# A change to a kernel

A Trainium2 kernel in raw Bass. Each change is traced through the code before it is run; then its result is given, and at the end why.

## The inputs

From the reference program:

~~~python
kernel_name = 'mk_gnn_ffn_d1_gnn_r8_6b59af'
~~~

The reference program's inputs, by name, type and shape:

~~~text
x: float32 [1250, 512]
src: int32 [20000]
dst: int32 [20000]
L0_gnn_Wq: float32 [512, 2048]
L0_gnn_bq: float32 [2048]
L0_gnn_Wk: float32 [512, 2048]
L0_gnn_bk: float32 [2048]
L0_gnn_Wv: float32 [512, 2048]
L0_gnn_bv: float32 [2048]
L0_gnn_Wskip: float32 [512, 2048]
L0_gnn_bskip: float32 [2048]
L0_gnn_Wlin: float32 [2048, 512]
L0_gnn_blin: float32 [512]
L0_gnn_gamma: float32 [512]
L0_gnn_beta: float32 [512]
L0_ffn_and_w1: float32 [160, 160]
L0_ffn_and_b1: float32 [160]
L0_ffn_and_w2: float32 [160, 160]
L0_ffn_and_b2: float32 [160]
L0_ffn_or_w1: float32 [160, 160]
L0_ffn_or_b1: float32 [160]
L0_ffn_or_w2: float32 [160, 160]
L0_ffn_or_b2: float32 [160]
L0_ffn_xor_w1: float32 [160, 160]
L0_ffn_xor_b1: float32 [160]
L0_ffn_xor_w2: float32 [160, 160]
L0_ffn_xor_b2: float32 [160]
~~~

## The kernel

This version passes the check below. Parts that the changes do not touch are left out, as marked.

~~~python
from contextlib import ExitStack
import numpy as np
import concourse.bass as bass
from concourse import mybir
F32 = mybir.dt.float32
F32R = mybir.dt.float32r
BF16 = mybir.dt.bfloat16
F16 = mybir.dt.float16
I32 = mybir.dt.int32
U16 = mybir.dt.uint16
U8 = mybir.dt.uint8
ALU = mybir.AluOpType
ACT = mybir.ActivationFunctionType
AX_X = mybir.AxisListType.X
N = 1250
E = 20000
D = 512
H = 4
P = 128
R = 125
NT = N // R
ET = E // R
KC = D // P
GT = 2
GC = GT * R
NG = NT // GT
RESULTS = 3
RING = 6
MARGIN = 2
SCALE = 1.0 / float(np.sqrt(D))
MASKED = 1.0e30
EPS = 1e-5
BANK = 512
HID = 160
FEAT = 6
ROUND = 12582912.0
LO_HI_OUT = 80
G_PROD, M_PROD, K_PROD = range(3)
LAST_G = 3 * (H - 1)
COLS = [(0, 512), (512, 512), (1024, N - 1024)]
PLANES = 3
NP = -(-N // PLANES)
PT_GROUPS = [(0, 4), (4, 4), (8, 2)]
def window(d):
    share = ET // NT
    return range(max(0, share * d - MARGIN), min(ET, share * (d + 1) + MARGIN))
def part(d, i):
    w = window(d)
    return w[len(w) * i // KC:len(w) * (i + 1) // KC]
def operands(p):
    h, kind = divmod(p, 3)
    return [5 * h + 2 * kind + i for i in range(2 if kind < K_PROD else 1)]
def graph_layer(nc, x, src, dst, weights, bias_cols, blin, gamma, beta, mlp_w1, mlp_w2, mlp_b2, out):
    mats = nc.dram_tensor("products", [2 * H, P, 2, KC, D], F32).ap()
    with ExitStack() as ctx:
        at = [(nc.sbuf_base + 63) // 64 * 64]
        sizes = {F32: 4, F32R: 4, I32: 4, BF16: 2, F16: 2, U16: 2}
        def put(name, shape, dt):
            t = nc.alloc_sbuf_tensor_at(name, shape, dt, offset=at[0])
            at[0] += (int(np.prod(shape[1:])) * sizes[dt] + 31) // 32 * 32
            return t
        def sem(name):
            return ctx.enter_context(nc.semaphore(name))
        xT = [put(f"xT_{s}", [P, KC, N], F32R) for s in ("hi", "lo")]
        count = put("count", [P, NT, PLANES * NP + 1], U16)
        acc = put("acc", [P, NT, D], F32)
# ... lines 67 to 100 left out
        prod = [prod_parts[:, s] for s in range(2)]
        onehot_src = [put(f"onehot_src{i}", [P, N if i == 0 else NP + 1], BF16) for i in range(RING)]
        onehot_dst = [put(f"onehot_dst{i}", [P, R], BF16) for i in range(RING)]
        node_id = put("node_id", [P, N], F16)
# ... lines 105 to 122 left out
        tail_at = at[0]
        mbuf = put("mbuf", [P, 2, KC, D], F32R)
        gbuf = put("gbuf", [P, 2, KC, D], F32R)
        tT = [put(f"tT{i}", [P, 2, KC, GC], F32R) for i in range(2)]
# ... lines 127 to 146 left out
        ps_s = ctx.enter_context(nc.psum_tensor("ps_s", [P, 3 * BANK], F32))
        ps_t = ctx.enter_context(nc.psum_tensor("ps_t", [P, 2, BANK], F32))
        ps_o = ctx.enter_context(nc.psum_tensor("ps_o", [P, BANK], F32))
        ps_r = ctx.enter_context(nc.psum_tensor("ps_r", [P, 2, BANK], F32))
        wbank = [ps_t[:, 0, :], ps_t[:, 1, :], ps_o[:, :], ps_r[:, 0, :]]
        ps_brow = ps_r[0:4, 1, :]
        ps_uv = ps_s[0:2 * H, BANK:3 * BANK].rearrange("p (a n) -> p a n", a=2)
        ps_uvT = [ps_s[:, BANK * (1 + a):BANK * (1 + a) + KC * 2 * H] for a in range(2)]
        ps_bcast = [ps_s[0:R, 2 * BANK:3 * BANK], ps_r[0:R, 1, :]]
        ps_cd = ps_s[0:R, 0:NT * 2 * H].rearrange("p (t s h) -> p t h s", s=2, h=H)
        ps_cc = ps_s[0:R, NT * 2 * H:NT * 2 * H + H]
# ... lines 158 to 183 left out
        count_final = sem("count_final")
        rot_done, rot_hi, rot_free = sem("rot_done"), sem("rot_hi"), sem("rot_free")
        scores_done, mask_ready, top_ready, shift_ready, nbias_ready, exp_done, prob_ready, zcl_ready = (
            sem("scores_done"), sem("mask_ready"), sem("top_ready"), sem("shift_ready"),
            sem("nbias_ready"), sem("exp_done"), sem("prob_ready"), sem("zcl_ready"))
        zinv_ready = sem("zinv_ready")
        pt_done, pt_hi, pt_free = sem("pt_done"), sem("pt_hi"), sem("pt_free")
        out_ps, acc_ready = sem("out_ps"), sem("acc_ready")
        tail_step = sem("tail_step")
        h_var, h_rstd, h_norm, h_res = sem("h_var"), sem("h_rstd"), sem("h_norm"), sem("h_res")
        z_var, z_rstd, z_norm = sem("z_var"), sem("z_rstd"), sem("z_norm")
        feat_ready, featT_ready, z_final, o_ready = (sem("feat_ready"), sem("featT_ready"), sem("z_final"),
                                                     sem("o_ready"))
        block = ctx.enter_context(nc.Block())
        def last_use(n):
            h, m = divmod(n, 5)
            return 3 * h + (0, 0, 1, 2, 2)[m]
        fill = {}
        for last in (False, True):
            c = NT
            for k in range(NT + 6):
                if last and 0 <= k - 5 < NT:
                    fill[last, "hid", k - 5] = c
                    c += 2
                if k % 2 and k < NT - 1:
                    fill[last, "t", k] = c
                    c += 2
                if last and 0 <= k - 4 < NT:
                    fill[last, "feat", k - 4] = c
                    c += 1
        def side_fills(last, k):
            if k % 2 and k < NT - 1:
                return [(fill[last, "t", k] + half, k // 2 + 1, half) for half in range(2)]
            if not last and k in (NT, NT + 1):
                return [(8 + k, 0, k - NT)]
            return []
        def g0_row(h):
            return g0[:, bass.ds(h, 1), :].rearrange("p h k -> p (h k)")
        def g0_col(h, c):
            return g0[:, bass.ds(h, 1), c]
        def cd_col(h, d):
            return cd[0:R, d, bass.ds(h, 1)]
        def rot(h, local):
            return 2 + 20 * h + local
        @block.sync
        def _(sp):
            sp.dma_start(edge_i[0:R, 0, :], src).then_inc(edges_in, 16)
            sp.dma_start(edge_i[0:R, 1, :], dst).then_inc(edges_in, 16)
            for n in range(5 * H):
                if n >= 2:
                    sp.wait_ge(split_ready[n % 2], n // 2)
                sp.dma_start(stage[n % 2][:], weights[n % 5][n // 5]).then_inc(stage_in[n % 2], 16)
                if n == 1:
                    sp.dma_start(bcol[:], bias_cols).then_inc(bias_in, 16)
                    sp.dma_start(acc[0:R, :, :], x.rearrange("(t p) n -> p t n", p=R)).then_inc(x_in, 16)
                    sp.dma_start(srow_bc[0:R, :], blin.partition_broadcast(R)).then_inc(bias_in, 16)
            sp.wait_ge(prod_done, 12 * H)
            for i in range(KC):
                sp.wait_ge(prod_out[i], 32 * H)
            sp.dma_start(gbuf[:].bitcast(F32), mats[0]).then_inc(g_in, 16)
            sp.dma_start(mbuf[:].bitcast(F32), mats[1]).then_inc(m_in, 16)
            with sp.Fori(0, H - 1) as h:
                sp.wait_ge(rot_done, rot(h, 10))
                sp.dma_start(mbuf[:].bitcast(F32), mats[bass.ds(2 * h + 3, 1)][0]).then_inc(m_in, 16)
                sp.wait_ge(rot_done, rot(h, 18))
                sp.dma_start(gbuf[:].bitcast(F32), mats[bass.ds(2 * h + 2, 1)][0]).then_inc(g_in, 16)
            sp.wait_ge(rot_done, rot(H - 1, 10))
            sp.dma_start(gamma_bc[0:R, :], gamma.partition_broadcast(R)).then_inc(tail_in, 16)
            sp.dma_start(beta_bc[0:R, :], beta.partition_broadcast(R)).then_inc(tail_in, 16)
            sp.dma_start(w2_bc[0:R, :], mlp_w2.partition_broadcast(R)).then_inc(tail_in, 16)
            sp.dma_start(b2_bc[0:R, :], mlp_b2.partition_broadcast(R)).then_inc(tail_in, 16)
            for i in range(3):
                sp.dma_start(w1_raw[FEAT * i:FEAT * i + FEAT, :], mlp_w1).then_inc(tail_in, 16)
            for t in range(NT + 4):
                if t < NT:
                    if t >= 1:
                        sp.wait_ge(h_res, t)
                    sp.dma_start(xres[0:R, :], x[R * t:R * t + R, :]).then_inc(xres_in, 16)
                if t >= 4:
                    done = t - 4
                    sp.wait_ge(o_ready, done + 1)
                    sp.dma_start(out[R * done:R * done + R, :],
                                 acc[0:R, done, :]).then_inc(out_done, 16)
            sp.wait_ge(out_done, 16 * NT)
        @block.gpsimd
        def _(pool):
# ... lines 270 to 277 left out
            pool.wait_ge(pool_step, 6)
            nc.gpsimd.affine_select(out=ident[:], in_=ident[:], compare_op=ALU.not_equal, fill=1.0, base=0,
                                    pattern=[[-1, P]], channel_multiplier=1).then_inc(consts_ready, 1)
            nc.gpsimd.iota(bits_w[0:R, :], [[0, 4], [-1, 16]], base=16, channel_multiplier=0,
                           allow_small_or_imprecise_dtypes=True).then_inc(consts_ready, 1)
            nc.gpsimd.iota(nib_id[0:R, :], [[1, 16]], base=int(ROUND), channel_multiplier=0,
                           allow_small_or_imprecise_dtypes=True).then_inc(consts_ready, 1)
            nc.gpsimd.affine_select(out=sel[:, 0, :], in_=sel[:, 0, :], compare_op=ALU.is_ge, fill=1.0,
                                    base=-2, pattern=[[0, R]], channel_multiplier=1).then_inc(consts_ready, 1)
            nc.gpsimd.affine_select(out=sel[:, 1, :], in_=sel[:, 1, :], compare_op=ALU.is_ge, fill=1.0,
                                    base=1, pattern=[[0, R]], channel_multiplier=-1).then_inc(consts_ready, 1)
            def store_product(p, i):
                pool.wait_ge(prod_free, 4 * p + i + 1)
                pool.dma_start(mats[2 * (p // 3) + p % 3, :, :, i],
                               prod_parts[:, :, i, :].bitcast(F32)).then_inc(prod_out[i], 16)
            def split_lo(p):
                for n in operands(p):
                    if n % 2:
                        pool.wait_ge(hi_ready[1], n // 2 + 1)
                        nc.gpsimd.tensor_tensor(opnd[n % 4][1][:], stage[1][:], opnd[n % 4][0][:].bitcast(F32),
                                                ALU.subtract).then_inc(split_ready[1], 1)
            steps = [6]
            def link(ins):
                steps[0] += 1
                ins.then_inc(pool_step, 1)
                pool.wait_ge(pool_step, steps[0])
            def factors(t, ready):
                link(nc.gpsimd.tensor_scalar(veps[0:R, t], mv[0:R, t, 1], EPS, None, ALU.add))
                link(nc.gpsimd.tensor_tensor(rstd[0:R, t], veps[0:R, t], eps_pow[0:R, t], ALU.pow))
                link(nc.gpsimd.tensor_tensor(nmr[0:R, t], mv[0:R, t, 0], rstd[0:R, t], ALU.mult))
                nc.gpsimd.tensor_scalar(nmr[0:R, t], nmr[0:R, t], -1.0, None, ALU.mult).then_inc(ready, 1)
# ... lines 309 to 320 left out
            for base, way in ((-FEAT, 1), (2 * FEAT - 1, -1)):
                link(nc.gpsimd.affine_select(out=row_mask[:, 0:1], in_=row_mask[:, 0:1], compare_op=ALU.is_ge,
                                             fill=0.0, base=base, pattern=[[0, 1]], channel_multiplier=way))
            nc.gpsimd.tensor_scalar(row_mask[:, 1:2], row_mask[:, 0:1], -1.0, 1.0, ALU.mult,
                                    ALU.add).then_inc(rows_marked, 1)
# ... lines 326 to 345 left out
        def _(act):
            def split_hi(p, odd):
                for n in operands(p):
                    if n % 2 == odd:
                        act.wait_ge(stage_in[odd], 16 * (n // 2 + 1))
                        if n >= 4:
                            act.wait_ge(prod_done, 4 * last_use(n - 4) + 4)
                        nc.scalar.activation(opnd[n % 4][0][:], stage[odd][:], ACT.Copy).then_inc(hi_ready[odd], 1)
            def save_counts(d):
                act.wait_ge(onehot_used, sum(len(window(t)) for t in range(d + 1)))
                if d:
                    act.wait_ge(count_saved, (PLANES + 1) * d)
                nc.scalar.activation(packed[0:R, 0:NP], ps_s[0:R, 0:NP], ACT.Copy).then_inc(packed_ready, 1)
                act.wait_ge(packed_ready, d + 1)
                planes = packed[0:R, 0:NP].bitcast(U8).rearrange("p (n b) -> p b n", b=4)
                for b in range(PLANES + 1):
                    to = count[0:R, d, NP * b:NP * b + NP] if b < PLANES else onehot_src[0][0:R, NP + 1:2 * NP + 1]
                    nc.scalar.activation(to, planes[:, b, :], ACT.Copy,
                                         accum_out=planesum[0:R, d, b:b + 1]).then_inc(count_saved, 1)
            act.wait_ge(consts_ready, 1)
            nc.scalar.activation(ident_r[:], ident[:], ACT.Copy).then_inc(consts_ready, 1)
            def save_product_hi(p, i):
                h, kind = divmod(p, 3)
                if kind == K_PROD:
                    if h == H - 1:
                        act.wait_ge(prod_free, 4 * p + i + 1)
                        act.wait_ge(prod_out[i], 32 * H)
                        nc.scalar.activation(prod[0][:, i, :], acc[:, i, :], ACT.Copy).then_inc(prod_hi, 1)
                    return
                act.wait_ge(prod_done, 4 * p + i + 1)
                if p:
                    act.wait_ge(prod_out[i], 16 * (2 * h + kind))
                nc.scalar.activation(prod[0][:, i, :], wbank[i], ACT.Copy).then_inc(prod_hi, 1)
            split_hi(0, 0)
            split_hi(0, 1)
            save_counts(0)
            for p in range(3 * H):
                for i in range(KC):
                    save_product_hi(p, i)
                    if i < 2 and p + 1 < 3 * H:
                        split_hi(p + 1, 1 - i)
                    if p == 1:
                        act.wait_ge(ln_rstd, 1)
                        for t in range(NT * i // KC, NT * (i + 1) // KC):
                            nc.scalar.activation(acc[0:R, t, :], acc[0:R, t, :], ACT.Identity,
                                                 scale=rstd[0:R, t:t + 1],
                                                 bias=nmr[0:R, t:t + 1]).then_inc(xn_ready, 1)
                if p + 1 < NT:
                    save_counts(p + 1)
                if p == 1:
                    for t in range(NT):
                        act.wait_ge(xt_done, t + 1)
                        nc.scalar.activation(xT[0][:, :, R * t:R * t + R],
                                             wbank[t % 4][:, 0:KC * R].rearrange("p (k r) -> p k r", k=KC),
                                             ACT.Copy).then_inc(xt_hi, 1)
            def mask(d):
                nc.scalar.activation(maskb[0:R, :], count[0:R, d, 0:N], ACT.Relu, scale=-MASKED,
                                     bias=big[0:R, 0:1]).then_inc(mask_ready, 1)
            def rotating_hi(h, local, kind, a):
                r = rot(h, local)
                act.wait_ge(rot_done, r + 1)
                if kind == "y":
                    nc.scalar.activation(y[0:R, 0, a, :], ps_r[0:R, local % 2, :], ACT.Copy).then_inc(rot_hi, 1)
                    return
                g, half = a
                for j in range(2):
                    c = 2 * half + j
                    ins = nc.scalar.activation(tT[g % 2][:, 0, c, :], ps_r[:, local % 2, GC * j:GC * j + GC],
                                               ACT.Identity, bias=g0_now[:, c:c + 1])
                ins.then_inc(rot_hi, 1)
            def pt_high(h, d, groups):
                for j in groups:
                    a, w = PT_GROUPS[j]
                    m = 3 * (NT * h + d) + j
                    act.wait_ge(pt_done, m + 1)
                    nc.scalar.activation(pT[d % 2][0:R, 0, a:a + w, :],
                                         ps_t[0:R, (3 * d + j) % 2, 0:w * R].rearrange("p (k r) -> p k r", k=w),
                                         ACT.Copy).then_inc(pt_hi, 1)
            def tail(k):
                if 0 <= k - 2 < NT:
                    t = k - 2
                    act.wait_ge(h_rstd, t + 1)
                    normed(acc[0:R, t, :], t, h_norm)
            def tail_result(k):
                if 0 <= k - 4 < NT:
                    t = k - 4
                    act.wait_ge(z_rstd, t + 1)
                    if t >= RESULTS:
                        act.wait_ge(o_ready, t - RESULTS + 1)
                    normed(xz[t % RESULTS][0:R, :], t, z_norm)
            def normed(dst, t, ready):
                nc.scalar.activation(dst, acc[0:R, t, :], ACT.Identity, scale=rstd[0:R, t:t + 1],
                                     bias=nmr[0:R, t:t + 1]).then_inc(ready, 1)
            def take_g0(h):
                nc.scalar.activation(g0_now[:], g0_row(h), ACT.Copy).then_inc(g0_taken, 1)
                act.wait_ge(g0_taken, h + 1)
            act.wait_ge(g0_ready, 1)
            take_g0(0)
            for half in range(2):
                rotating_hi(0, half - 2, "t", (0, half))
            act.wait_ge(count_final, 1)
            mask(0)
            def head(h, last):
                for t in range(NT):
                    rotating_hi(h, t, "y", t)
                for d in range(NT + 4 if last else NT + 2):
                    n = NT * h + d
                    if last:
                        tail_result(d)
                    if 0 <= d - 2 < NT:
                        pt_high(h, d - 2, [2])
                    if d < NT:
                        act.wait_ge(nbias_ready, n + 1)
                        nc.scalar.activation(prob[d % 2][0:R, :], prob[d % 2][0:R, :], ACT.Exp, scale=SCALE,
                                             bias=nbias[0:R, d:d + 1]).then_inc(exp_done, 1)
                        if not (last and d == NT - 1):
                            act.wait_ge(top_ready, n + 2)
                            mask((d + 1) % NT)
                    if not last and d == NT:
                        take_g0(h + 1)
                    for local, g, half in side_fills(last, d):
                        rotating_hi(h, local, "t", (g, half))
                    if 0 <= d - 1 < NT:
                        pt_high(h, d - 1, [0, 1])
                    if last:
                        tail(d)
            with act.Fori(0, H - 1) as h:
                head(h, False)
            head(H - 1, True)
        @block.vector
        def _(dve):
            steps = [0]
            def link(ins):
                steps[0] += 1
                ins.then_inc(dve_step, 1)
                dve.wait_ge(dve_step, steps[0])
            def split_lo(p):
                for n in operands(p):
                    if n % 2 == 0:
                        dve.wait_ge(hi_ready[0], n // 2 + 1)
                        nc.vector.tensor_tensor(opnd[n % 4][1][:], stage[0][:], opnd[n % 4][0][:].bitcast(F32),
                                                ALU.subtract).then_inc(split_ready[0], 1)
            made = [0]
            def onehots(d, some):
                for t in some:
                    i = made[0]
                    if i >= RING:
                        dve.wait_ge(onehot_used, i - RING + 1)
                    nc.vector.tensor_scalar(onehot_src[i % RING][0:R, 0:NP], node_id[0:R, 0:NP],
                                            edge_p[0:R, 0, t:t + 1], edge_p[0:R, 1, t:t + 1],
                                            ALU.is_equal, ALU.mult)
                    nc.vector.tensor_scalar(onehot_dst[i % RING][0:R, :], node_id[0:R, R * d:R * d + R],
                                            edge_f[0:R, 1, t:t + 1], None, ALU.is_equal).then_inc(onehot_ready, 1)
                    made[0] += 1
            def skip_lo(i):
                dve.wait_ge(prod_hi, 8 * H + i + 1)
                nc.vector.tensor_tensor(prod[1][:, i, :], acc[:, i, :], prod[0][:, i, :].bitcast(F32),
                                        ALU.subtract).then_inc(ksplit_ready, 1)
            def save_product(p, some):
                h, kind = divmod(p, 3)
                for i in some:
                    dve.wait_ge(prod_done, 4 * p + i + 1)
                    if kind == K_PROD:
                        a = acc[:, i, :]
                        if h == 0:
                            ins = nc.vector.tensor_copy(a, wbank[i])
                        else:
                            ins = nc.vector.tensor_tensor(a, wbank[i], a, ALU.add)
                        ins.then_inc(prod_free, 1)
                        continue
                    dve.wait_ge(prod_hi, 4 * (2 * h + kind) + i + 1)
                    ins = nc.vector.tensor_tensor(prod[1][:, i, :], wbank[i], prod[0][:, i, :].bitcast(F32),
                                                  ALU.subtract)
# ... lines 519 to 538 left out
            for b in range(4):
                if b < 2:
# ... lines 541 to 543 left out
                    both = bcol[:, b, :].rearrange("p (h k) -> p h k", h=H)
                else:
                    hi, lo, both = bpart[:, :, 2 * b - 4], bpart[:, :, 2 * b - 3], bcol[:, b, :]
                link(nc.vector.tensor_copy(hi, both))
# ... lines 548 to 551 left out
            for p in range(3 * H):
# ... lines 553 to 594 left out
                if p == 1:
                    for t in range(NT):
                        dve.wait_ge(xt_hi, t + 1)
                        nc.vector.tensor_tensor(xT[1][:, :, R * t:R * t + R],
                                                wbank[t % 4][:, 0:KC * R].rearrange("p (k r) -> p k r", k=KC),
                                                xT[0][:, :, R * t:R * t + R].bitcast(F32),
                                                ALU.subtract).then_inc(xt_free, 1)
            dve.wait_ge(cd_done, 1)
# ... lines 603 to 625 left out
                    def rows_again(t):
                        nc.vector.tensor_scalar(onehot_src[0][0:R, :], node_id[0:R, :],
                                                edge_f[0:R, 0, bass.ds(t, 1)], None, ALU.is_equal)
                        nc.vector.tensor_scalar(onehot_dst[0][0:R, :], node_id[0:R, R * d:R * d + R],
                                                edge_f[0:R, 1, bass.ds(t, 1)], None,
                                                ALU.is_equal).then_inc(again_ready, 1)
# ... lines 632 to 634 left out
                        rows_again(t)
                    dve.wait_ge(again_used, ET * (d + 1))
                    nc.vector.tensor_reduce(rowsum[0:R, d:d + 1], ps_s[0:R, 0:N], AX_X, ALU.add)
                    nc.vector.tensor_copy(count[0:R, d, 0:N], ps_s[0:R, 0:N]).then_inc(again_saved, 1)
                dve.wait_ge(again_saved, NT)
            nc.vector.tensor_scalar(has[0:R, :], rowsum[0:R, :], 0.0, None, ALU.is_gt).then_inc(count_final, 1)
            dve.wait_ge(bcast_saved, 2)
            dve.wait_ge(count_final, 1)
            for t in range(NT):
                dve.wait_ge(skip_done, t + 1)
                bank = ps_o[0:R, :] if t % 2 == 0 else ps_r[0:R, 0, :]
                nc.vector.scalar_tensor_tensor(out=acc[0:R, t, :], in0=vrow_bc[0:R, :], scalar=has[0:R, t:t + 1],
                                               in1=bank, op0=ALU.mult, op1=ALU.add).then_inc(skip_free, 1)
                dve.wait_ge(skip_free, t + 1)
                nc.vector.tensor_tensor(acc[0:R, t, :], acc[0:R, t, :], srow_bc[0:R, :],
                                        ALU.add).then_inc(acc_ready, 1)
            def rotating_lo(h, local, kind, a, last=False):
                highs = local if kind == "y" or not last else NT + 2 * (a[0] - 1) + a[1]
                dve.wait_ge(rot_hi, rot(h, highs) + 1)
                if kind == "y":
                    nc.vector.tensor_tensor(y[0:R, 1, a, :], ps_r[0:R, local % 2, :],
                                            y[0:R, 0, a, :].bitcast(F32), ALU.subtract).then_inc(rot_free, 1)
                    return
                g, half, head = a
                for j in range(2):
                    c = 2 * half + j
                    ins = nc.vector.scalar_tensor_tensor(
                        out=tT[g % 2][:, 1, c, :], in0=ps_r[:, local % 2, GC * j:GC * j + GC],
                        scalar=g0_col(head, c), in1=tT[g % 2][:, 0, c, :].bitcast(F32),
                        op0=ALU.add, op1=ALU.subtract)
                ins.then_inc(rot_free, 1)
            def pt_low(h, d, groups):
                for j in groups:
                    a, w = PT_GROUPS[j]
                    m = 3 * (NT * h + d) + j
                    dve.wait_ge(pt_hi, m + 1)
                    nc.vector.tensor_tensor(pT[d % 2][0:R, 1, a:a + w, :],
                                            ps_t[0:R, (3 * d + j) % 2, 0:w * R].rearrange("p (k r) -> p k r", k=w),
                                            pT[d % 2][0:R, 0, a:a + w, :].bitcast(F32),
                                            ALU.subtract).then_inc(pt_free, 1)
            def add_out(h, d):
                n = NT * h + d
                dve.wait_ge(out_ps, n + 1)
                dve.wait_ge(zinv_ready, n + 1)
                nc.vector.scalar_tensor_tensor(out=acc[0:R, d, :], in0=ps_o[0:R, :], scalar=zinv[0:R, d:d + 1],
                                               in1=acc[0:R, d, :], op0=ALU.mult, op1=ALU.add).then_inc(acc_ready, 1)
            tails = [0]
            def chain(ins):
                tails[0] += 1
                ins.then_inc(tail_step, 1)
                dve.wait_ge(tail_step, tails[0])
            def moments(t, src, ready):
                chain(nc.vector.bn_stats(stats[0:R, t, :], src))
                nc.vector.bn_aggr(mv[0:R, t, :], stats[0:R, t, :]).then_inc(ready, 1)
# ... lines 689 to 699 left out
            s_gate = [small[0:R, 98 + i:99 + i] for i in range(2)]
            def split_w1():
                dve.wait_ge(tail_in, 7 * 16)
                dve.wait_ge(rows_marked, 1)
                chain(nc.vector.tensor_copy(w1_parts[:], w1_raw))
                chain(nc.vector.tensor_tensor(w1_raw, w1_raw, w1_parts[:].bitcast(F32), ALU.subtract))
                chain(nc.vector.tensor_scalar(w1_parts[:], w1_parts[:].bitcast(F32), row_mask[:, 1:2], None, ALU.mult))
                nc.vector.scalar_tensor_tensor(out=w1_parts[:], in0=w1_raw, scalar=row_mask[:, 0:1],
                                               in1=w1_parts[:].bitcast(F32), op0=ALU.mult,
                                               op1=ALU.add).then_inc(w1_ready, 1)
# ... lines 710 to 740 left out
            def feat_copy(t):
                local = fill[True, "feat", t]
                dve.wait_ge(rot_done, rot(H - 1, local) + 1)
                nc.vector.tensor_copy(featT[:], ps_r[0:3 * FEAT, local % 2, 0:2 * R].rearrange(
                    "p (r n) -> p r n", r=2)).then_inc(rot_free, 1)
            def results(t):
                z = xz[t % RESULTS]
                local = fill[True, "hid", t]
                for r in range(2):
                    dve.wait_ge(rot_done, rot(H - 1, local + r) + 1)
                    hid = ps_r[0:R, (local + r) % 2, 0:3 * HID]
                    for o in range(3):
                        h_o = hid[:, HID * o:HID * o + HID]
                        ins = nc.vector.scalar_tensor_tensor(out=h_o, in0=h_o, scalar=0.0,
                                                             in1=w2_bc[0:R, HID * o:HID * o + HID], op0=ALU.max,
                                                             op1=ALU.mult, accum_out=s_y[:, r, o:o + 1])
                    ins.then_inc(rot_free, 1)
                dve.wait_ge(rot_free, rot(H - 1, local + 1) + 1)
                chain(nc.vector.tensor_tensor(s_y, s_y, b2_bc[0:R, :].unsqueeze(1).broadcast_to([R, 2, 3]),
                                              ALU.add))
# ... lines 761 to 765 left out
                    ins = nc.vector.tensor_scalar(s_one[:, r, :], nib_id[0:R, :], s_sel[:, r:r + 1],
                                                  s_gate[t % 2], ALU.is_equal, ALU.mult)
                chain(ins)
                o = z[0:R, LO_HI_OUT:LO_HI_OUT + 32]
                nc.vector.tensor_tensor(o, o, hot, ALU.add).then_inc(z_final, 1)
            def tail(k):
                if 0 <= k - 4 < NT:
                    feat_copy(k - 4)
                if 0 <= k - 2 < NT:
                    dve.wait_ge(acc_ready, NT * H + k - 1)
                    moments(k - 2, acc[0:R, k - 2, :], h_var)
                if 0 <= k - 3 < NT:
                    dve.wait_ge(h_res, k - 2)
                    moments(k - 3, acc[0:R, k - 3, :], z_var)
            for half in range(2):
                rotating_lo(0, half - 2, "t", (0, half, 0))
            def head(h, last):
                for t in range(NT):
                    rotating_lo(h, t, "y", t, last)
                if last:
                    split_w1()
                for d in range(NT + 6 if last else NT + 2):
                    n = NT * h + d
                    if 0 <= d - 2 < NT:
                        pt_low(h, d - 2, [2])
                    if last and 0 <= d - 5 < NT:
                        results(d - 5)
                    if last and 0 <= d - 4 < NT:
                        features(d - 4)
                    if d < NT:
                        dve.wait_ge(scores_done, n + 1)
                        dve.wait_ge(mask_ready, n + 1)
                        nc.vector.memset(total[:], 0.0)
                        nc.vector.tensor_tensor_reduce(prob[d % 2][0:R, :], ps_s[0:R, 0:N], maskb[0:R, :], 1.0,
                                                       -0.1 * MASKED, ALU.subtract, ALU.max,
                                                       top[0:R, d:d + 1]).then_inc(top_ready, 1)
                        dve.wait_ge(top_ready, n + 2)
                        nc.vector.tensor_tensor(shift[0:R, d:d + 1], top[0:R, d:d + 1], cd_col(h, d),
                                                ALU.add).then_inc(shift_ready, 1)
                        dve.wait_ge(shift_ready, n + 1)
                        nc.vector.tensor_scalar(nbias[0:R, d:d + 1], cd_col(h, d), shift[0:R, d:d + 1],
                                                SCALE, ALU.subtract, ALU.mult).then_inc(nbias_ready, 1)
                    for local, g, half in side_fills(last, d):
                        rotating_lo(h, local, "t", (g, half, h if g else h + 1), last)
                    if d < NT:
                        dve.wait_ge(exp_done, n + 1)
                        nc.vector.tensor_tensor_reduce(prob[d % 2][0:R, :], prob[d % 2][0:R, :],
                                                       count[0:R, d, 0:N], 1.0, 0.0, ALU.mult, ALU.add,
                                                       zsum[0:R, d:d + 1]).then_inc(prob_ready, 1)
                        dve.wait_ge(prob_ready, n + 1)
                        nc.vector.tensor_scalar(zcl[0:R, d:d + 1], zsum[0:R, d:d + 1], 1.0e-30, None,
                                                ALU.max).then_inc(zcl_ready, 1)
                        dve.wait_ge(zcl_ready, n + 1)
                        nc.vector.reciprocal(zinv[0:R, d:d + 1], zcl[0:R, d:d + 1]).then_inc(zinv_ready, 1)
                    if 2 <= d < NT + 2:
                        add_out(h, d - 2)
                    if 0 <= d - 1 < NT:
                        pt_low(h, d - 1, [0, 1])
                    if last:
                        tail(d)
            with dve.Fori(0, H - 1) as h:
                head(h, False)
            head(H - 1, True)
        @block.tensor
        def _(pe):
            def mm3(out_, a, b, start, stop):
                nc.tensor.matmul(out_, a[0], b[0], start=start, stop=False)
                nc.tensor.matmul(out_, a[0], b[1], start=False, stop=False)
                return nc.tensor.matmul(out_, a[1], b[0], start=False, stop=stop)
            def product(p):
                h, kind = divmod(p, 3)
                for n in operands(p):
                    pe.wait_ge(split_ready[n % 2], n // 2 + 1)
                left = opnd[(5 * h + (0, 2, 4)[kind]) % 4]
                right = opnd[(5 * h + (1, 3, 3)[kind]) % 4]
                for i in range(KC):
                    if p:
                        pe.wait_ge(prod_free, 4 * (p - 1) + i + 1)
# ... lines 844 to 847 left out
                    for k in range(KC):
                        if h == 0 and kind != G_PROD and k == KC - 1:
                            for kk in range(KC):
                                for s in range(2):
                                    nc.tensor.matmul(o[:, P * kk:P * kk + P], left[s][:, kk, cols], ident_r[:],
                                                     start=False, stop=False)
                        ins = mm3(o, [left[s][:, k, cols] for s in range(2)], [right[s][:, k, :] for s in range(2)],
                                  k == 0, k == KC - 1)
                    ins.then_inc(prod_done, 1)
                    if i == 0 and kind == G_PROD:
                        uv_parts(h, left, right)
                    if i == 0 and kind == K_PROD:
                        bias_rows(h, right)
                    if p + 1 < NT:
# ... lines 862 to 864 left out
            def uv_parts(h, wq, wk):
                if h == 0:
                    pe.wait_ge(bias_parts, 1)
                for a, (w, b) in enumerate(((wq, 1), (wk, 0))):
                    for k in range(KC):
                        at = 2 * H * (KC * h + k)
                        for s in range(2):
                            ins = nc.tensor.matmul(ps_uv[:, a, :], bpad[:, b, at:at + 2 * H], w[s][:, k, :],
                                                   start=(h == 0 and k == 0 and s == 0),
                                                   stop=(h == H - 1 and k == KC - 1 and s == 1))
                if h == H - 1:
                    ins.then_inc(uv_done, 1)
            def bias_rows(h, wlin):
                for k in range(KC):
                    w = bpart[:, KC * h + k, :]
                    nc.tensor.matmul(ps_brow, w, wlin[0][:, k, :], start=(h == 0 and k == 0), stop=False)
                    if h == 0:
                        nc.tensor.matmul(ps_brow[:, P * k:P * k + P], w, ident_r[:], start=False, stop=False)
                    ins = nc.tensor.matmul(ps_brow, w, wlin[1][:, k, :], start=False,
                                           stop=(h == H - 1 and k == KC - 1))
                if h == H - 1:
                    ins.then_inc(brow_done, 1)
            def cd_by_rows():
                pe.wait_ge(g0_ready, 1)
                for c, w in COLS:
                    for k in range(KC):
                        for s in range(2):
                            ins = nc.tensor.matmul(ps_s[0:2 * H, c:c + w],
                                                   u_parts[:, k, :, :].rearrange("p s h -> p (s h)"),
                                                   xT[s][:, k, c:c + w], start=(k == 0 and s == 0),
                                                   stop=(k == KC - 1 and s == 1))
                ins.then_inc(cd_rows_done, 1)
            used = [0]
            def count_part(d, i):
                if d and i == 0:
                    pe.wait_ge(packed_ready, d)
                for t in part(d, i):
                    n = used[0]
                    pe.wait_ge(onehot_ready, n + 1)
                    nc.tensor.matmul(ps_s[0:R, 0:NP], onehot_dst[n % RING][0:R, :], onehot_src[n % RING][0:R, 0:NP],
                                     start=(t == window(d)[0]),
                                     stop=(t == window(d)[-1])).then_inc(onehot_used, 1)
                    used[0] += 1
# ... lines 908 to 910 left out
            for p in range(3 * H):
# ... lines 912 to 919 left out
                if p == 1:
                    for t in range(NT):
                        if t < 4:
                            pe.wait_ge(prod_free, 4 + t + 1)
                        else:
                            pe.wait_ge(xt_free, t - 3)
                        pe.wait_ge(xn_ready, t + 1)
# ... lines 927 to 941 left out
            def skip_tile(t):
                if t >= 2:
                    pe.wait_ge(skip_free, t - 1)
                o = ps_o[0:R, :] if t % 2 == 0 else ps_r[0:R, 0, :]
                for k in range(KC):
                    ins = mm3(o, [xT[s][:, k, R * t:R * t + R] for s in range(2)], [prod[s][:, k, :] for s in range(2)],
                              k == 0, k == KC - 1)
                ins.then_inc(skip_done, 1)
# ... lines 950 to 955 left out
            with pe.If(missed > 0):
                pe.wait_ge(bcast_saved, 2)
                for d in range(NT):
                    if d:
                        pe.wait_ge(again_saved, d)
                    def step(t, start, stop):
                        pe.wait_ge(again_ready, ET * d + t + 1)
                        for c, w in COLS:
                            ins = nc.tensor.matmul(ps_s[0:R, c:c + w], onehot_dst[0][0:R, :],
                                                   onehot_src[0][0:R, c:c + w], start=start, stop=stop)
                        ins.then_inc(again_used, 1)
                    step(0, True, False)
                    with pe.Fori(1, ET - 1) as t:
                        step(t, False, False)
                    step(ET - 1, False, True)
            for t in range(2, NT):
                skip_tile(t)
            def score_side(h, local, half, g, first=False):
                r = rot(h, local)
                if not first:
                    pe.wait_ge(rot_free, r - 1)
                for j in range(2):
                    c = 2 * half + j
                    for k in range(KC):
                        ins = mm3(ps_r[:, local % 2, GC * j:GC * j + GC],
                                  [gbuf[:, s, k, P * c:P * c + P] for s in range(2)],
                                  [xT[s][:, k, GC * g:GC * g + GC] for s in range(2)], k == 0, k == KC - 1)
                ins.then_inc(rot_done, 1)
            def scores(h, d, cols, last):
                n = NT * h + d
                if cols[0] == 0:
                    pe.wait_ge(top_ready, n + 1)
                    if d % 2 == 0:
                        pe.wait_ge(rot_free, rot(h, (fill[last, "t", d - 1] if d else -2) + 2))
                g = d // GT
                for c, w in [COLS[i] for i in cols]:
                    for k in range(KC):
                        ins = mm3(ps_s[0:R, c:c + w],
                                  [tT[g % 2][:, s, k, R * (d % 2):R * (d % 2) + R] for s in range(2)],
                                  [xT[s][:, k, c:c + w] for s in range(2)], k == 0, k == KC - 1)
                if cols[-1] == len(COLS) - 1:
                    ins.then_inc(scores_done, 1)
            def transposes(h, d, groups):
                n = NT * h + d
                pe.wait_ge(prob_ready, n + 1)
                for j in groups:
                    a, w = PT_GROUPS[j]
                    pe.wait_ge(pt_free, 3 * n + (2 if j == 2 else 1))
                    for k in range(w):
                        ins = nc.tensor.transpose(ps_t[0:R, (3 * d + j) % 2, R * k:R * k + R],
                                                  prob[d % 2][0:R, R * (a + k):R * (a + k) + R], ident[0:R, 0:R])
                    ins.then_inc(pt_done, 1)
            def outputs(h, d):
                n = NT * h + d
                pe.wait_ge(pt_free, 3 * n + 3)
                pe.wait_ge(acc_ready, NT + n)
                if d == 0:
                    pe.wait_ge(rot_free, rot(h, NT))
                for t in range(NT):
                    if t == PT_GROUPS[2][0]:
                        pe.wait_ge(pt_free, 3 * n + 4)
                    ins = mm3(ps_o[0:R, :], [pT[d % 2][0:R, s, t, :] for s in range(2)],
                              [y[0:R, s, t, :] for s in range(2)], t == 0, t == NT - 1)
                ins.then_inc(out_ps, 1)
            pe.wait_ge(g_in, 16)
            pe.wait_ge(skip_free, NT)
            pe.wait_ge(brow_saved, 1)
            for half in range(2):
                score_side(0, half - 2, half, 0, first=True)
            pe.wait_ge(bcast_saved, 2)
            pe.wait_ge(cd_ready, 1)
            pe.wait_ge(count_final, 1)
            def head(h, last):
                pe.wait_ge(m_in, 16 * (h + 1))
                for t in range(NT):
                    r = rot(h, t)
                    pe.wait_ge(rot_free, r - 1)
                    for k in range(KC):
                        ins = mm3(ps_r[0:R, t % 2, :], [xT[s][:, k, R * t:R * t + R] for s in range(2)],
                                  [mbuf[:, s, k, :] for s in range(2)], k == 0, k == KC - 1)
                    ins.then_inc(rot_done, 1)
                for d in range(NT + 6 if last else NT + 2):
                    if d < NT:
                        scores(h, d, [0], last)
                    if not last and d == NT + 1:
                        score_side(h, 19, 1, 0)
                    if 0 <= d - 2 < NT:
                        transposes(h, d - 2, [2])
                    if last and 0 <= d - 5 < NT:
                        t = d - 5
                        for r in range(2):
                            local = fill[True, "hid", t] + r
                            pe.wait_ge(rot_free, rot(h, local) - 1)
                            if r == 0:
                                pe.wait_ge(w1_ready, 1)
                                pe.wait_ge(rot_free, rot(h, fill[True, "feat", t]) + 1)
                            nc.tensor.matmul(ps_r[0:R, local % 2, 0:3 * HID], featT[:, r, :], w1_parts[:],
                                             start=True, stop=True).then_inc(rot_done, 1)
                    if d < NT:
                        scores(h, d, [1, 2], last)
                    if d != NT + 1:
                        for local, g, half in side_fills(last, d):
                            if g == 0:
                                pe.wait_ge(g_in, 16 * (h + 2))
                            score_side(h, local, half, g)
                    if 2 <= d < NT + 2:
                        outputs(h, d - 2)
                    if 0 <= d - 1 < NT:
                        transposes(h, d - 1, [0, 1])
                    if last and 0 <= d - 4 < NT:
                        t = d - 4
                        local = fill[True, "feat", t]
                        pe.wait_ge(rot_free, rot(h, local) - 1)
                        pe.wait_ge(feat_ready, t + 1)
                        for r in range(2):
                            ins = nc.tensor.transpose(ps_r[0:3 * FEAT, local % 2, R * r:R * r + R],
                                                      feat3[0:R, r, :].bitcast(F32),
                                                      ident[0:R, 0:R])
                        ins.then_inc(rot_done, 1)
            with pe.Fori(0, H - 1) as h:
                head(h, False)
            head(H - 1, True)
_INS = ["x", "src", "dst", "Wq", "Wk", "Wv", "Wlin", "Wskip", "biases", "blin", "gamma", "beta", "mlp_w1",
        "mlp_w2", "mlp_b2"]
def kernel(**inputs):
    import concourse.bacc as _bacc
    from concourse.bass_utils import run_bass_kernel_spmd as _run
    def g(name):
        return np.ascontiguousarray(inputs[name])
    def rows_first(w):
        return np.ascontiguousarray(w.reshape(H, KC, P, D).transpose(0, 2, 1, 3))
    ops = ("and", "or", "xor")
    w1 = [g(f"L0_ffn_{o}_w1") for o in ops]
    feats = [np.concatenate([w1[i][r] for i in range(3)]) for r in (0, 1, 44, 45, 46)]
# ... lines 1090 to 1107 left out
    }
    nc = _bacc.Bacc("TRN2", target_bir_lowering=False, num_devices=1)
    ap = {n: nc.dram_tensor(f"in_{n}", a.shape, mybir.dt.from_np(a.dtype), kind="ExternalInput").ap()
          for n, a in arrays.items()}
    out = nc.dram_tensor("out_0", (N, D), F32, kind="ExternalOutput").ap()
# ... lines 1113 to 1117 left out
~~~

## The check

Each version is built for the chip and then run in the instruction-level simulator with its race detector on. The run must end, and the outputs must be finite and agree with the reference within bounds. A version can fail by a data race, a semaphore race, a deadlock, NaN or inf, wrong values, a read of memory that it has not written, or a refusal by the build. The simulator fills memory that was never written with NaN and refuses most reads of bytes that still belong to an earlier tile. The race detector takes semaphore waits and drains, with what follows from them, as order. Queue order serves between TensorE's matmuls and transposes, except in the row-tile case below; on another engine it does not order a compute instruction's write after an earlier compute instruction's read, whatever the distance. It also counts as data races, when nothing orders them, two engines on one PSUM bank and 32-partition quadrant, reads included; two matmuls from different row tiles of one tiling mode into one bank and quadrant; and two Pool instructions in which different Q7 cores both read or both write the same 16 partitions, the cores being counted from each operand's start partition. A wait on an engine's compute instruction covers its earlier compute instructions. Most reads of SBUF or PSUM bytes last written under another tensor's name are refused, padding included.

## Change 1, to the kernel above

~~~diff
--- before.py
+++ after.py
@@ -200,7 +200,9 @@
             return 3 * h + (0, 0, 1, 2, 2)[m]
         fill = {}
         for last in (False, True):
-            c = NT
+            for t in range(NT - 2):
+                fill[last, "y", t] = t
+            c = NT - 2
             for k in range(NT + 6):
                 if last and 0 <= k - 5 < NT:
                     fill[last, "hid", k - 5] = c
@@ -208,9 +210,13 @@
                 if k % 2 and k < NT - 1:
                     fill[last, "t", k] = c
                     c += 2
+                if k < 2:
+                    fill[last, "y", NT - 2 + k] = c
+                    c += 1
                 if last and 0 <= k - 4 < NT:
                     fill[last, "feat", k - 4] = c
                     c += 1
+        LAST_Y = fill[False, "y", NT - 1]
         def side_fills(last, k):
             if k % 2 and k < NT - 1:
                 return [(fill[last, "t", k] + half, k // 2 + 1, half) for half in range(2)]
@@ -243,11 +249,11 @@
             sp.dma_start(gbuf[:].bitcast(F32), mats[0]).then_inc(g_in, 16)
             sp.dma_start(mbuf[:].bitcast(F32), mats[1]).then_inc(m_in, 16)
             with sp.Fori(0, H - 1) as h:
-                sp.wait_ge(rot_done, rot(h, 10))
+                sp.wait_ge(rot_done, rot(h, LAST_Y + 1))
                 sp.dma_start(mbuf[:].bitcast(F32), mats[bass.ds(2 * h + 3, 1)][0]).then_inc(m_in, 16)
                 sp.wait_ge(rot_done, rot(h, 18))
                 sp.dma_start(gbuf[:].bitcast(F32), mats[bass.ds(2 * h + 2, 1)][0]).then_inc(g_in, 16)
-            sp.wait_ge(rot_done, rot(H - 1, 10))
+            sp.wait_ge(rot_done, rot(H - 1, LAST_Y + 1))
             sp.dma_start(gamma_bc[0:R, :], gamma.partition_broadcast(R)).then_inc(tail_in, 16)
             sp.dma_start(beta_bc[0:R, :], beta.partition_broadcast(R)).then_inc(tail_in, 16)
             sp.dma_start(w2_bc[0:R, :], mlp_w2.partition_broadcast(R)).then_inc(tail_in, 16)
@@ -390,14 +396,14 @@
                             nc.scalar.activation(acc[0:R, t, :], acc[0:R, t, :], ACT.Identity,
                                                  scale=rstd[0:R, t:t + 1],
                                                  bias=nmr[0:R, t:t + 1]).then_inc(xn_ready, 1)
-                if p + 1 < NT:
-                    save_counts(p + 1)
                 if p == 1:
                     for t in range(NT):
                         act.wait_ge(xt_done, t + 1)
                         nc.scalar.activation(xT[0][:, :, R * t:R * t + R],
                                              wbank[t % 4][:, 0:KC * R].rearrange("p (k r) -> p k r", k=KC),
                                              ACT.Copy).then_inc(xt_hi, 1)
+                if p + 1 < NT:
+                    save_counts(p + 1)
             def mask(d):
                 nc.scalar.activation(maskb[0:R, :], count[0:R, d, 0:N], ACT.Relu, scale=-MASKED,
                                      bias=big[0:R, 0:1]).then_inc(mask_ready, 1)
@@ -446,7 +452,7 @@
             act.wait_ge(count_final, 1)
             mask(0)
             def head(h, last):
-                for t in range(NT):
+                for t in range(NT - 2):
                     rotating_hi(h, t, "y", t)
                 for d in range(NT + 4 if last else NT + 2):
                     n = NT * h + d
@@ -465,6 +471,8 @@
                         take_g0(h + 1)
                     for local, g, half in side_fills(last, d):
                         rotating_hi(h, local, "t", (g, half))
+                    if d < 2:
+                        rotating_hi(h, fill[last, "y", NT - 2 + d], "y", NT - 2 + d)
                     if 0 <= d - 1 < NT:
                         pt_high(h, d - 1, [0, 1])
                     if last:
@@ -649,7 +657,7 @@
                 nc.vector.tensor_tensor(acc[0:R, t, :], acc[0:R, t, :], srow_bc[0:R, :],
                                         ALU.add).then_inc(acc_ready, 1)
             def rotating_lo(h, local, kind, a, last=False):
-                highs = local if kind == "y" or not last else NT + 2 * (a[0] - 1) + a[1]
+                highs = local if local < LAST_Y or not last or kind == "y" else NT + 2 * (a[0] - 1) + a[1]
                 dve.wait_ge(rot_hi, rot(h, highs) + 1)
                 if kind == "y":
                     nc.vector.tensor_tensor(y[0:R, 1, a, :], ps_r[0:R, local % 2, :],
@@ -780,7 +788,7 @@
             for half in range(2):
                 rotating_lo(0, half - 2, "t", (0, half, 0))
             def head(h, last):
-                for t in range(NT):
+                for t in range(NT - 2):
                     rotating_lo(h, t, "y", t, last)
                 if last:
                     split_w1()
@@ -817,6 +825,8 @@
                                                 ALU.max).then_inc(zcl_ready, 1)
                         dve.wait_ge(zcl_ready, n + 1)
                         nc.vector.reciprocal(zinv[0:R, d:d + 1], zcl[0:R, d:d + 1]).then_inc(zinv_ready, 1)
+                    if d < 2:
+                        rotating_lo(h, fill[last, "y", NT - 2 + d], "y", NT - 2 + d, last)
                     if 2 <= d < NT + 2:
                         add_out(h, d - 2)
                     if 0 <= d - 1 < NT:
@@ -981,6 +991,12 @@
                                   [gbuf[:, s, k, P * c:P * c + P] for s in range(2)],
                                   [xT[s][:, k, GC * g:GC * g + GC] for s in range(2)], k == 0, k == KC - 1)
                 ins.then_inc(rot_done, 1)
+            def values(h, local, t):
+                pe.wait_ge(rot_free, rot(h, local) - 1)
+                for k in range(KC):
+                    ins = mm3(ps_r[0:R, local % 2, :], [xT[s][:, k, R * t:R * t + R] for s in range(2)],
+                              [mbuf[:, s, k, :] for s in range(2)], k == 0, k == KC - 1)
+                ins.then_inc(rot_done, 1)
             def scores(h, d, cols, last):
                 n = NT * h + d
                 if cols[0] == 0:
@@ -1010,7 +1026,7 @@
                 pe.wait_ge(pt_free, 3 * n + 3)
                 pe.wait_ge(acc_ready, NT + n)
                 if d == 0:
-                    pe.wait_ge(rot_free, rot(h, NT))
+                    pe.wait_ge(rot_free, rot(h, LAST_Y + 1))
                 for t in range(NT):
                     if t == PT_GROUPS[2][0]:
                         pe.wait_ge(pt_free, 3 * n + 4)
@@ -1027,13 +1043,8 @@
             pe.wait_ge(count_final, 1)
             def head(h, last):
                 pe.wait_ge(m_in, 16 * (h + 1))
-                for t in range(NT):
-                    r = rot(h, t)
-                    pe.wait_ge(rot_free, r - 1)
-                    for k in range(KC):
-                        ins = mm3(ps_r[0:R, t % 2, :], [xT[s][:, k, R * t:R * t + R] for s in range(2)],
-                                  [mbuf[:, s, k, :] for s in range(2)], k == 0, k == KC - 1)
-                    ins.then_inc(rot_done, 1)
+                for t in range(NT - 2):
+                    values(h, t, t)
                 for d in range(NT + 6 if last else NT + 2):
                     if d < NT:
                         scores(h, d, [0], last)
@@ -1058,6 +1069,8 @@
                             if g == 0:
                                 pe.wait_ge(g_in, 16 * (h + 2))
                             score_side(h, local, half, g)
+                    if d < 2:
+                        values(h, fill[last, "y", NT - 2 + d], NT - 2 + d)
                     if 2 <= d < NT + 2:
                         outputs(h, d - 2)
                     if 0 <= d - 1 < NT:
~~~

### Trace

1. The hunks in order.
 - `fill`: "y" entries; rows 0..7 first, rows 8 and 9 placed at k = 0 and 1; `LAST_Y`.
 - SP: the two `rot_done` waits go from `rot(h, 10)` to `rot(h, LAST_Y + 1)`, gating `mbuf` reloads and the `tail_in` DMAs.
 - ACT product loop: `save_counts(p + 1)` moves behind the xT evacuation at p == 1.
 - ACT head: y loop shortened to 8; `rotating_hi` of row 8 or 9 after the side fills at d < 2.
 - DVE `rotating_lo`: the `highs` expression.
 - DVE head: y loop shortened to 8; rows 8 and 9 after `zinv` at d < 2.
 - PE: helper `values`; `outputs` waits for `LAST_Y + 1`; y loop shortened; rows 8 and 9 at d < 2. Banks are the two of `ps_r`.

2. Numbering. NT = 10. Rows 0..7 get locals 0..7 and c = 8. At k = 0, row 8 gets 8. At k = 1, "t" gets 9 and 10, then row 9 gets 11, so `LAST_Y` = 11. At k = 3, 5, 7, "t" gets 12, 14, 16 when not last, ending at 17; locals 18 and 19 stay with the next head's g0. That is 20 per head, matching `rot(h, local)` = 2 + 20h + local. In the last head: t3 = 12, feat0 = 14, hid0 = 15, t5 = 17, feat1 = 19, as the old numbering gave.

3. Do the three engines follow one order? PE: `values` 8 at d = 0; `score_side` 9, 10, then `values` 11 at d = 1. ACT: row 8 at the end of d = 0, then 9, 10, 11. DVE: 8 after `zinv` at d = 0, 9 and 10 before `exp_done` at d = 1, 11 after `zinv`. All are 8, 9, 10, 11, so the counters mean the same locals.

4. Bank reuse in `ps_r`. `values` waits `rot_free` >= rot(h, local) - 1, which is local - 2 freed, the earlier user of bank local % 2. For 8 that is local 6, for 11 it is local 9. The wait closes both write-after-read and bank sharing.

5. `highs`. Last head, t at k = 1: locals 9 and 10 are below 11, so they are used directly. At k = 3, g = 2: 10 + 2 + half = 12, 13. At k = 5, g = 3: 14, 15; feat0 increments `rot_done` and `rot_free` but no `rot_hi`, so ACT's count there is indeed 14 and 15. Row 9 uses 11. The counts agree.

6. Readers of y and tT. `outputs(h, 0)` runs at d = 2 and waits rot(h, 12), so local 11 is freed: both halves of y row 9 are written. `scores` at d = 2 waits rot(h, 9 + 2), so local 10 is freed and tT[1] is complete. In the next head the y rows are overwritten only after `rot_done` of a later PE instruction, whose completion covers the earlier output matmuls.

7. `mbuf` reload in the loop. SP waits rot(h, 12), which is reached only when local 11, the last `mbuf` reader, has completed. The loop heads h = 0..2 have no DVE wait on that DMA; only PE waits `m_in` at the start of the next head. Trip h = 0: SP sees rot_done 14 during d = 1, reloads, then waits rot(0, 18) for `gbuf`. No cycle there.

8. Non-last head at d = 0 and 1. PE `score_side` 10 needs local 8 freed. DVE frees it at the end of d = 0 after `exp_done` and `rot_hi` for local 8. ACT issues Exp, then mask(1) on `top_ready` n + 2, then row 8, whose matmuls came just after the scores. PE `values` 11 needs local 9, freed by DVE before its `exp_done` wait of d = 1. ACT then does row 9 ahead of `pt_high(0)`, and PE does `values` 11 ahead of `transposes(0)`. These heads progress.

9. The `save_counts` move. After product 1, ACT now waits `xt_done` first and saves count 2 afterwards. PE's `count_part(3, 0)` waits `packed_ready` 3 only at p = 2, after the p == 1 transposes. `save_counts` reads `ps_s` bank 0, while the xT copies use `wbank`. The printed lines show no cycle; DVE's lines 553 to 594 are left out and are not guessed at.

10. The second SP wait, `sp.wait_ge(rot_done, rot(H - 1, LAST_Y + 1))`, is rot(3, 12) = 2 + 60 + 12 = 74. Behind it on SP sit the four broadcast DMAs and the three `w1_raw` DMAs, 7 × 16 = 112 on `tail_in`. Who waits for these? `split_w1` on DVE: `dve.wait_ge(tail_in, 7 * 16)`, called under `if last:` after the y loop and before the d loop. Can rot_done reach 74 while DVE stands there?

11. Last head, h = 3, n starting at 30. PE issues rows 0..7; rot_done becomes rot(3, 7) + 1 = 70. DVE frees these in its short loop and then stands in `split_w1`. PE d = 0: `scores` waits `top_ready` >= 31. DVE's own wait for n + 2 right after its increment shows one extra early increment, so 30 earlier tiles give 31, and the wait passes. `values` 8 needs local 6 freed, which holds; rot_done = 71.

12. PE d = 1: `scores(3, 1, [0])` executes `pe.wait_ge(top_ready, n + 1)` with n = 31, which is 32. The 32nd increment comes from DVE's `tensor_tensor_reduce` at d = 0 of this head, behind `split_w1`. PE therefore cannot reach `score_side` 9 and 10 or `values` 11, and rot_done stays at 71.

13. Does another path supply 74 or 112? Only PE increments `rot_done`, in program order. The printed `tail_in` increments are exactly the seven behind SP's wait. ACT at d = 0 waits `nbias_ready`, which also comes from DVE's d loop. In the version before, rot(3, 10) = 72 needed only locals 0..9, all produced before any d = 0 score, so `split_w1` could be fed; now local 11 lies after a step that needs DVE past it.

14. The cycle is SP on rot_done 74, PE on top_ready 32, DVE on tail_in 112, SP again. It contains no timing choice. The three loop heads before it run to the end by steps 7 and 8, and steps 3 to 6 show no race or stale value to be met earlier. The forecast is a hang in the last head, met on every schedule.

Verdict before the run: it deadlocks (chance of passing: 3 in 100).

### Result

The version deadlocked.

~~~text
DeadlockException: Deadlock detected!
simulate(): machine quiescent with 57 timeline(s) still parked — deadlock:
  core 0 I-1266: parked on SemWait { wait: SyncWait { sync_type: semaphore, id: 168, ant_name: Some("nbias_ready"), wait_mode: sem_ge_imm, wait_value: Some(31), wait_reg: None }, receive_overhead_ns: 8 }
  core 0 I-228: parked on SemWait { wait: SyncWait { sync_type: semaphore, id: 161, ant_name: Some("rot_done"), wait_mode: sem_ge_imm, wait_value: Some(74), wait_reg: None }, receive_overhead_ns: 0 }
  core 0 I-3180: parked on SemWait { wait: SyncWait { sync_type: semaphore, id: 103, ant_name: Some("tail_in"), wait_mode: sem_ge_imm, wait_value: Some(112), wait_reg: None }, receive_overhead_ns: 11 }
[cut]
~~~

## Trying a fix

Steps 10 to 14 found it: `rot_done` 74 is SP's wait, `tail_in` 112 is `split_w1`'s, `nbias_ready` 31 is ACT's first of the last head. The printed message is cut. `split_w1` must follow row 9's release, yet precede DVE's first `tail` work and `w1_ready`'s use.

~~~diff
--- before.py
+++ after.py
@@ -791,6 +791,4 @@
                 for t in range(NT - 2):
                     rotating_lo(h, t, "y", t, last)
-                if last:
-                    split_w1()
                 for d in range(NT + 6 if last else NT + 2):
                     n = NT * h + d
@@ -828,4 +826,6 @@
                     if d < 2:
                         rotating_lo(h, fill[last, "y", NT - 2 + d], "y", NT - 2 + d, last)
+                    if last and d == 1:
+                        split_w1()
                     if 2 <= d < NT + 2:
                         add_out(h, d - 2)
~~~

DVE reaches `split_w1` only after local 11 has been read, so `rot_done` has reached 74 and SP can issue all seven DMAs without DVE. `w1_ready` still comes before PE needs it at d = 5, and `moments` at d = 2 stays behind the `tail_in` wait. The SP guard on `mbuf` is unchanged. The remaining risk lies in the left-out placement of the tail tensors and Pool's tail, or in a fault that the hang hid. Chance of passing: 88 in 100.

The patched version passed the check.

The run confirms that the hang is gone. The patch cures the fault and keeps the change; it was not run on a chip. It gives up `split_w1` ahead of the last head's d loop: DVE now waits for the seven DMAs at d = 1, before `pt_low` of tile 0. The printed lines do not show that `split_w1` must "precede DVE's first `tail` work". The start of d = 2 looks like another place. Nor does the cycle require `split_w1` to "follow row 9's release": once DVE has freed local 9 at d = 1, PE's `values` 11 has what it waits for, and `rot_done` can reach 74 without DVE.

## Why change 1 failed

The deciding rule is from the code: each stream stops at its wait, so what a wait asks for must be producible without that stream's later instructions. Before the change, every local that SP counted came ahead of the last head's d loop, which protected `split_w1()` in front of it. A chip should hang too; the Trainium skill's page on debugging hangs names an unsatisfiable set of semaphore waits as a usual cause.

The trace in hindsight. The forecast was right, and steps 10 to 13 decided it; recounting gives the same numbers.

Step 5's reason is short: besides `feat0`, the two locals of `hid0`, 15 and 16, also increment no `rot_hi`, and the three together turn local 17 into 14.

Step 9 rests partly on left-out lines, since the call of `count_part` and most of DVE's product loop are not printed; the patched version keeps the moved `save_counts`, which settles that doubt in the simulator. The extra `top_ready` increment in step 11 was inferred from DVE's printed waits. The trace named no second fault, and the patched version's run showed none.

To carry over. When a change moves production of a counted event later in a loop, check every wait raised to that count, and follow what sits behind it to any engine that must run before the moved producer can issue. Do this for the peeled last trip too, where extra calls such as `split_w1()` add waits.
